# A change to a kernel

A Trainium2 kernel in raw Bass. Each change is traced through the code before it is run; then its result is given, and at the end why.

## The inputs

From the reference program:

~~~python
kernel_name = 'mk_xattn_ffn_d2_seqx_r4_e6f02d'
~~~

The reference program's inputs, by name, type and shape:

~~~text
x: float32 [64, 128, 512]
ctx_2048: float32 [64, 128, 512]
L0_ffn_w_up: float32 [1024, 512]
L0_ffn_w_down: float32 [512, 1024]
L1_ffn_workspace: float32 [16, 512]
L1_ffn_compete_w: float32 [16, 512]
L1_ffn_compete_b: float32 [16]
L1_ffn_write_w: float32 [512, 512]
L1_ffn_write_b: float32 [512]
L1_ffn_in_proj_w: float32 [1536, 512]
L1_ffn_in_proj_b: float32 [1536]
L1_ffn_out_proj_w: float32 [512, 512]
L1_ffn_out_proj_b: float32 [512]
L1_ffn_ig_w: float32 [1, 512]
L1_ffn_ig_b: float32 [1]
L1_ffn_norm_pre_w: float32 [512]
L1_ffn_norm_post_w: float32 [512]
~~~

## The kernel

This version passes the check below. Parts that the changes do not touch are left out, as marked.

~~~python
from contextlib import ExitStack
import concourse.bass as bass
from concourse import mybir
F32 = mybir.dt.float32
BF16 = mybir.dt.bfloat16
ALU = mybir.AluOpType
ACT = mybir.ActivationFunctionType
AX = mybir.AxisListType
def at_least(eng, sem, count):
    if isinstance(count, int) and count <= 0:
        return
    assert isinstance(count, int) or count.min_val >= 1
    eng.wait_ge(sem, count)
# ... lines 14 to 16 left out
    def wait_ge(self, sem, count):
        self.eng.wait_ge(sem, count)
        if not isinstance(count, int):
            self.eng.sem_inc(self.passed, 1)
# ... lines 21 to 30 left out
class Step:
    GROUPS, SLOTS = 128, 3
    def __init__(self, turn, k):
        self.turn, self.k = turn, k
    def exists(self, ahead):
        return not isinstance(self.turn, int) or 0 <= self.k + ahead < self.GROUPS
# ... lines 37 to 46 left out
    def pair(self, ahead):
        return self.turn * 3 + (self.k + ahead) // 2
# ... lines 49 to 57 left out
def attention0(nc, x, ctx, ctxT, ident, heads_out):
    B, C, M = x.shape
# ... lines 60 to 67 left out
    NB = Step.SLOTS
    SCALE = float(D) ** -0.5
    assert GROUPS == Step.GROUPS
    with ExitStack() as st:
# ... lines 72 to 83 left out
        stats = sb("stats", [128, 6], F32)
        mean_var = sb("mean_var", [128, NB, 2], F32)
        var_eps = sb("var_eps", [128, 1], F32)
        rstd = sb("rstd", [128, 1], F32)
# ... lines 88 to 102 left out
        x_loaded = [sem(f"x_loaded{i}") for i in range(NB)]
# ... lines 104 to 109 left out
        stats_done, moments_done, pool_chain = sem("stats_done"), sem("moments_done"), sem("pool_chain")
# ... lines 111 to 139 left out
            def step(s):
                if s.half(8) == 0 and s.exists(8):
                    b, i = s.batch(8), s.slot(8)
                    at_least(held, q_split_done, b - (NB - 1))
                    at_least(held, k_split_done, b - (NB - 1))
                    at_least(held, v_done, b - (NB - 1))
                    sp.dma_start(x_in[:, i, :], by_channel(x[b])).then_inc(x_loaded[i], 16)
                    sp.dma_start(c_in[:, i, :], by_channel(ctx[b])).then_inc(c_loaded[i], 16)
                    sp.dma_start(cT_in[:, i, :, :], ctxT[b].rearrange("(t p) c -> p t c", p=128)).then_inc(cT_loaded[i], 16)
                if s.half(4) == 0 and s.exists(4):
                    b, i = s.batch(4), s.slot(4)
                    held.wait_ge(q_split_done, b + 1)
                    held.wait_ge(k_split_done, b + 1)
                    at_least(held, scores_filled, (b - (NB - 1)) * (2 * SCORES))
                    for n, part in enumerate((0, 0, 1, 1, 0, 2)):
                        sp.dma_start(Q[i][n * D:(n + 1) * D, :, :], q_split[:, i, part, :]).then_inc(Q_loaded[i], 16)
                    for n, part in enumerate((0, 1, 0, 1, 2, 0)):
                        sp.dma_start(K[i][n * D:(n + 1) * D, :, :], k_split[:, i, part, :]).then_inc(K_loaded[i], 16)
# ... lines 158 to 213 left out
            def step(s):
                if s.exists(2):
                    g, p = s.group(2), s.half(2)
                    for u in range(2 * G):
                        dve.wait_ge(max_filled, g * (2 * G) + (u + 1))
                        dve.tensor_reduce(neg_max[:, p, 2 * u:2 * u + 2], max_ps[u % 2][:, :, :], AX.X, ALU.max,
                                          negate=True).then_inc(max_taken, 1)
                    dve.wait_ge(max_taken, g * (2 * G) + 2 * G)
                    at_least(dve, max_turned, g - 1)
                    dve.tensor_copy(max_parts[:, p, 0:G * NT], neg_max[:, p, :]).then_inc(max_hi_done, 1)
                    dve.wait_ge(max_hi_done, g + 1)
                    dve.tensor_tensor(max_parts[:, p, G * NT:2 * G * NT], neg_max[:, p, :], max_parts[:, p, 0:G * NT],
                                      ALU.subtract).then_inc(max_parts_done, 1)
                    dve.wait_ge(max_parts_done, g + 1)
                if s.half(7) == 0 and s.exists(7):
                    b, i = s.batch(7), s.slot(7)
                    dve.wait_ge(x_loaded[i], s.lap(7) * 16 + 16)
                    dve.bn_stats(stats[:, :], x_in[:, i, :]).then_inc(stats_done, 1)
                    at_least(dve, q_split_done, b - (NB - 1))
                    held.wait_ge(stats_done, b + 1)
                    dve.bn_aggr(mean_var[:, i, :], stats[:, :]).then_inc(moments_done, 1)
                    dve.wait_ge(moments_done, b + 1)
# ... lines 236 to 312 left out
        self.turn, self.k, self.n = turn, k, n
    def exists(self, back):
        return not isinstance(self.turn, int) or 0 <= self.k - back < self.n
# ... lines 316 to 321 left out
def pipeline(eng, n, depth, body, lead=8, ahead=0):
# ... lines 323 to 347 left out
        step = tmp.enter_context(nc.sbuf_tensor("w_step", [128, 2], F32))
        floor = tmp.enter_context(nc.sbuf_tensor("w_floor", [128, 1], F32))
        half = tmp.enter_context(nc.sbuf_tensor("w_half", [128, 1], F32))
# ... lines 351 to 399 left out
def ternary_ffn(nc, x, heads_out, recips, hadamard, ident, w_upT, w_downT, x_out):
    B, T, C = x.shape
    CK = C // 128
    I = w_upT.shape[1]
# ... lines 404 to 407 left out
    with ExitStack() as st:
# ... lines 409 to 416 left out
        stats, mean_var = sb("stats", [128, 6], F32), sb("mean_var", [128, 8, 2], F32)
        var_eps, rstd = sb("var_eps", [128, 8], F32), sb("rstd", [128, 8], F32)
# ... lines 419 to 441 left out
        x_loaded, o_loaded, r_loaded, sums_loaded, recips_stored = (
            [sem(f"{n}{i}") for i in range(4)] for n in ("x_loaded", "o_loaded", "r_loaded", "sums_loaded", "recips_stored"))
        x2_stored = [sem(f"x2_stored{i}") for i in range(2)]
        (preset, recip_done, scaled_done, x1_done, stats_done, moments_done, eps_done, rstd_done, z_done, za_done, zb_done) = map(
            sem, ("preset", "recip_done", "scaled_done", "x1_done", "stats_done", "moments_done", "eps_done", "rstd_done", "z_done", "za_done", "zb_done"))
# ... lines 447 to 481 left out
            def step(t):
                if t.exists(-2):
                    load_rows(t, -2)
                if t.exists(-4):
                    load_sums(t, -4)
                if t.exists(-3):
                    store_recips(t, -3)
                if t.exists(6):
                    b, i = t.batch(6), t.slot(6, 2)
                    held.wait_ge(x2_done, b + 1)
                    sp.dma_start(x_out[b], x2[:, i, :]).then_inc(x2_stored[i], 16)
# ... lines 493 to 751 left out
def causal_attention(nc, x, ctx, ctxT, ident, after, causal_cols, x_out):
    B, T, C = x.shape
    H, D = 16, 32
    G = 128 // D
    CK = C // 128
    SCALE = float(D) ** -0.5
    EPS = 1e-5
    with ExitStack() as st:
# ... lines 760 to 765 left out
        stats, mean_var = sb("stats", [128, 6], F32), sb("mean_var", [128, 2, 2], F32)
        var_eps, rstd, neg_half = sb("var_eps", [128, 1], F32), sb("rstd", [128, 2], F32), sb("neg_half", [128, 1], F32)
# ... lines 768 to 788 left out
        x_loaded = [sem(f"x_loaded{i}") for i in range(2)]
# ... lines 790 to 792 left out
        preset, stats_done, moments_done, eps_done, rstd_done, z_done = map(
# ... lines 794 to 809 left out
            def step(t):
                if t.exists(0):
                    b, j = t.batch(0), t.slot(0, 8)
                    at_least(held, x3_done, b - 7)
                    at_least(held, moments_done, b - 1)
                    sp.dma_start(x_in[:, j, :], x[b]).then_inc(x_loaded[t.slot(0, 2)], 16)
                    b, i = t.batch(0), t.slot(0, 2)
                    at_least(held, s_filled, (b - 1) * CK)
                    for h in range(G):
                        sp.dma_start(KD[i][h * D:(h + 1) * D, :, h, :],
                                     ctxT[b].rearrange("(c r) k -> r c k", r=128)[h * D:(h + 1) * D]).then_inc(k_loaded[i], 16)
                if t.exists(1):
                    b, i = t.batch(1), t.slot(1, 4)
                    at_least(held, oT_filled, b - 3)
                    sp.dma_start(V[i][:, :], ctx[b]).then_inc(v_loaded[i], 16)
                if t.exists(4):
                    b, i = t.batch(4), t.slot(4, 2)
                    held.wait_ge(x3_done, b + 1)
                    sp.dma_start(x_out[b], x3[:, i, :]).then_inc(x3_stored[i], 16)
# ... lines 829 to 839 left out
            def step(t):
                if t.exists(4):
                    b, i, j = t.batch(4), t.slot(4, 2), t.slot(4, 4)
                    held.wait_ge(o_sum_done, b + 1)
                    pool.tensor_tensor(o_norm[:, :].rearrange("p (h d) -> p h d", d=D), o_sum[:, i].rearrange("p (h d) -> p h d", d=D),
                                       recip[:, j].unsqueeze(2).to_broadcast([128, H, D]), ALU.mult).then_inc(o_norm_done, 1)
                    held.wait_ge(o_norm_done, b + 1)
                    at_least(held, x3_stored[i], t.lap(4, 2) * 16)
                    pool.tensor_tensor(x3[:, i, :], o_norm[:, :], x_in[:, t.slot(4, 8), :], ALU.add).then_inc(x3_done, 1)
                    held.wait_ge(x3_done, b + 1)
                if t.exists(0):
                    b, i = t.batch(0), t.slot(0, 2)
                    held.wait_ge(moments_done, b + 1)
                    pool.tensor_scalar(var_eps[:, :], mean_var[:, i, 1:2], 1.0, EPS, ALU.mult, ALU.add).then_inc(eps_done, 1)
                    held.wait_ge(eps_done, b + 1)
                    at_least(held, z_done, b - 1)
                    pool.tensor_tensor(rstd[:, i:i + 1], var_eps[:, :], neg_half[:, :], ALU.pow).then_inc(rstd_done, 1)
                    held.wait_ge(rstd_done, b + 1)
            pipeline(pool, B, 5, step)
        @block.vector
        def _(dve):
# ... lines 861 to 865 left out
            def step(t):
                for c in range(CK):
                    if t.exists(2):
# ... lines 869 to 874 left out
                        dve.tensor_scalar(bias[:, i, c * G:(c + 1) * G], neg_max[:, i, c * G:(c + 1) * G], cols[:, 0:1], SCALE,
                                          ALU.min, ALU.mult).then_inc(bias_done, 1)
                    if t.exists(4) and c == 0:
                        b, i, j = t.batch(4), t.slot(4, 2), t.slot(4, 4)
                        dve.wait_ge(masked_done, b + 1)
                        dve.scalar_tensor_tensor(total[:, j, :], masked[:, j, :], cols[:, 2:3], sums[:, j, :], ALU.mult, ALU.add).then_inc(total_done, 1)
# ... lines 881 to 892 left out
                    if t.exists(3) and c == 2:
# ... lines 894 to 897 left out
                        dve.tensor_tensor(masked_v[:, :].rearrange("p (h d) -> p h d", d=D), bank_a[:, :, :].rearrange("p c (g d) -> p (c g) d", d=D),
                                          masked[:, j].unsqueeze(2).to_broadcast([128, H, D]), ALU.mult).then_inc(masked_v_done, 1)
                    if t.exists(1) and c == 0:
                        b, i, j = t.batch(1), t.slot(1, 2), t.slot(1, 8)
                        dve.wait_ge(rstd_done, b + 1)
                        at_least(dve, qT_filled, b - 1)
                        dve.tensor_scalar(z[:, i, :], x_in[:, j, :], mean_var[:, i, 0:1], rstd[:, i:i + 1], ALU.subtract, ALU.mult).then_inc(z_done, 1)
                    if t.exists(0) and c == 1:
                        b, i, j = t.batch(0), t.slot(0, 2), t.slot(0, 8)
                        dve.wait_ge(x_loaded[i], t.lap(0, 2) * 16 + 16)
                        dve.bn_stats(stats[:, :], x_in[:, j, :]).then_inc(stats_done, 1)
                        at_least(held, z_done, b - 1)
                        held.wait_ge(stats_done, b + 1)
                        dve.bn_aggr(mean_var[:, i, :], stats[:, :]).then_inc(moments_done, 1)
            pipeline(dve, B, 5, step)
        @block.tensor
        def _(pe):
# ... lines 915 to 917 left out
            def step(t):
# ... lines 919 to 946 left out
                if t.exists(1):
                    b, i = t.batch(1), t.slot(1, 2)
                    pe.wait_ge(z_done, b + 1)
# ... lines 950 to 969 left out
        def _(act):
            act.wait_ge(const_in, 48)
            def step(t):
                for c in range(CK):
                    if t.exists(3) and c % 2 == 1:
                        b, i = t.batch(3), t.slot(3, 2)
                        act.wait_ge(pT_filled, b * CK + c + 1)
                        act.activation(PT[i][:, c * G:(c + 1) * G, :], pT_ps[1][:, :, :], ACT.Copy).then_inc(pT_odd_done, 1)
                    if t.exists(1) and c == CK - 1:
# ... lines 979 to 981 left out
                        act.activation(qT[i][:, :, :], bank_a[:, :, :], ACT.Copy).then_inc(qT_done, 1)
# ... lines 983 to 995 left out
                if t.exists(3):
# ... lines 997 to 999 left out
                    act.activation(oT[:, i], bank_b[:, :, :], ACT.Copy).then_inc(oT_done, 1)
            pipeline(act, B, 5, step)
class Unit:
    UNITS = 16
    def __init__(self, q, k, back):
        self.q, self.k = q, k - back
    def exists(self):
        return not isinstance(self.q, int) or 0 <= self.k < self.UNITS
    def n(self):
        return self.q * 4 + self.k
    def pair(self):
        return self.k % 2
    def second(self):
        return self.k % 4 >= 2
    def turn(self):
        return self.q + self.k // 4
    def eight(self):
# ... lines 1017 to 1028 stand in the diff
    S, K, H = 16, 4, 8
    D = C // H
    CK = C // 128
    NB = 8
# ... lines 1033 to 1035 left out
    with ExitStack() as st:
# ... lines 1037 to 1050 left out
        X = [sb(f"X{i}", [128, NB, C]) for i in range(2)]
# ... lines 1052 to 1054 left out
        stats, moments = sb("stats", [128, NB, 6]), sb("moments", [128, NB, 2])
        var_eps, rstd = sb("var_eps", [128, NB]), sb("rstd", [128, NB])
# ... lines 1057 to 1073 left out
        A = sb("A", [128, CK, NB, CK, 2 * S])
# ... lines 1075 to 1082 left out
        F = [ps(f"F{i}", [128, 512]) for i in range(3)]
        SC = [ps(f"SC{i}", [128, 512]) for i in range(2)]
# ... lines 1085 to 1087 left out
        x_loaded = [sem(f"x_loaded{i}") for i in range(2)]
# ... lines 1089 to 1091 left out
        (xT_filled, xT_done, x_sq_done, x_ms_done, x_r_done, lt_filled, lt_done, l_filled, lr_done, lg_filled, lg_done) = map(
            sem, ("xT_filled", "xT_done", "x_sq_done", "x_ms_done", "x_r_done", "lt_filled", "lt_done", "l_filled", "lr_done",
# ... lines 1094 to 1097 left out
        (ws_sq_done, ws_ms_done, ws_r_done, ws_done, ws_base_done, wsT_filled, wsT_done, kv_filled, kd_done, vd_done, bias_filled,
         bias_done, a_filled, a_done) = map(
            sem, ("ws_sq_done", "ws_ms_done", "ws_r_done", "ws_done", "ws_base_done", "wsT_filled", "wsT_done", "kv_filled",
                  "kd_done", "vd_done", "bias_filled", "bias_done", "a_filled", "a_done"))
# ... lines 1102 to 1106 left out
        stats_done, moments_done, eps_done, rstd_done, z_done = map(sem, ("stats_done", "moments_done", "eps_done", "rstd_done", "z_done"))
        z_part_done, z_square_done = sem("z_part_done"), sem("z_square_done")
        sp_passed, pool_passed, dve_passed = sem("sp_passed"), sem("pool_passed"), sem("dve_passed")
        block = st.enter_context(nc.Block())
# ... lines 1111 to 1117 stand in the diff
            if use >= 3:
                s, per, i = USES[use - 3]
                at_least(pe, s, u.n() * per + (i + 1))
            else:
                s, per, i = USES[use - 3 + len(USES)]
                at_least(pe, s, (u.n() - 1) * per + (i + 1))
            return F[use % 3]
        @block.sync
        def _(sp):
# ... lines 1127 to 1135 left out
            for i in range(2):
                for b in range(NB):
                    sp.dma_start(X[i][:, b, :], x[i * NB + b]).then_inc(x_loaded[i], 16)
            for dst, src in ((write_sb, write_wT), (wk_sb, wkT), (wv_sb, wvT), (wq_sb, wq), (wo_sb, out_wT)):
                sp.dma_start(dst[:, :, :], src.rearrange("(c p) n -> p c n", p=128)).then_inc(big_in, 16)
# ... lines 1141 to 1147 stand in the diff
                        sp.dma_start(x_first[:, b % 2, :], x[u.eight() * NB + b]).then_inc(x_first_loaded[b % 2], 16)
                    load_first(0)
                    load_first(1)
                    for b in range(NB):
                        held.wait_ge(out_ready, u.eight() * NB + (b + 1))
                        sp.dma_start(x_out[u.eight() * NB + b], out_sb[:, b % 2, :]).then_inc(out_stored[b % 2], 16)
                        if b + 2 < NB:
                            load_first(b + 2)
                        if not isinstance(u.q, int):
                            sp.dma_start(X[i][:, b, :], x[(u.eight() + 2) * NB + b]).then_inc(x_loaded[i], 16)
# ... lines 1158 to 1161 left out
        def _(pool):
# ... lines 1163 to 1169 left out
            def rms(sq, ms, r, ms_done, r_done, count, cols):
                pool.tensor_scalar(ms, sq, 1.0 / C, EPS, ALU.mult, ALU.add).then_inc(ms_done, 1)
# ... lines 1172 to 1178 stand in the diff
                    pool.tensor_scalar(var_eps[:, :], moments[:, :, 1], 1.0, NORM_EPS, ALU.mult, ALU.add).then_inc(eps_done, 1)
                    held.wait_ge(eps_done, e + 1)
                    at_least(held, z_done, e * NB)
                    pool.tensor_tensor(rstd[:, :], var_eps[:, :], neg_half[:, :], ALU.pow).then_inc(rstd_done, 1)
                    held.wait_ge(rstd_done, e + 1)
                    n = f.n()
                    at_least(held, x_ms_done, n)
                    pool.tensor_tensor(z_part[:, :], moments[:, :, 1], rstd[:, :], ALU.mult).then_inc(z_part_done, 1)
                    held.wait_ge(z_part_done, e + 1)
                    pool.tensor_tensor(z_square[:, :], z_part[:, :], rstd[:, :], ALU.mult).then_inc(z_square_done, 1)
                    held.wait_ge(z_square_done, e + 1)
                    at_least(held, lr_done, n)
                    pool.tensor_scalar(x_ms[:, :], z_square[:, :], 1.0, EPS, ALU.mult, ALU.add).then_inc(x_ms_done, 1)
                    held.wait_ge(x_ms_done, n + 1)
                    pool.tensor_tensor(x_r[:, :], x_ms[:, :], neg_half[:, :], ALU.pow).then_inc(x_r_done, 1)
                    held.wait_ge(x_r_done, n + 1)
                if f.exists() and f.second():
                    n = f.n()
# ... lines 1197 to 1203 stand in the diff
                        at_least(held, attT_filled, (n - 1) * 2 + (half + 1))
# ... lines 1205 to 1214 stand in the diff
                    if f.exists() and b == 5:
# ... lines 1216 to 1218 left out
                    if f.exists() and b == 6:
                        n = f.n()
                        held.wait_ge(ws_done, n + 1)
                        pool.tensor_tensor(ws_base[f.pair()][:, :], ws[f.pair()][:, :], write_b_row[:, :], ALU.add).then_inc(ws_base_done, 1)
                        held.wait_ge(ws_base_done, n + 1)
                if u.exists():
                    finish(u, NB - 1)
                    if u.second():
                        add_first(u, NB - 1)
            def add_bias(u, b):
                i, n = u.pair(), u.n()
                if b == 0:
                    at_least(held, gT_done, n * 2 + 2)
                    at_least(held, xT_done, n * NB + NB)
                    if u.second():
                        held.wait_ge(x_sq_done, u.eight() * NB + NB)
                    held.wait_ge(g_done, n * 2 + 2)
                pool.tensor_tensor(X[i][:, b, :], X[i][:, b, :], out_b_row[:, :], ALU.add).then_inc(x_biased, 1)
                held.wait_ge(x_biased, n * NB + (b + 1))
            def add_first(u, b):
                m = u.eight() * NB + b
                held.wait_ge(final_done, u.n() * NB + (b + 1))
                held.wait_ge(x_first_loaded[b % 2], (u.eight() * (NB // 2) + (b // 2 + 1)) * 16)
                pool.tensor_tensor(out_sb[:, b % 2, :], out_sb[:, b % 2, :], x_first[:, b % 2, :], ALU.add).then_inc(out_ready, 1)
                held.wait_ge(out_ready, m + 1)
            def finish(u, b):
# ... lines 1245 to 1248 left out
                if u.second() and b >= 1:
# ... lines 1250 to 1253 left out
        def _(dve):
            dve.wait_ge(small_in, 16 * (7 + 2 * NB))
            dve.wait_ge(preset, 7)
            dve.tensor_tensor(cw[:, :, 0:S], cw_in[:, :, :], pre_col[:, :].unsqueeze(2).to_broadcast([128, CK, S]), ALU.mult).then_inc(const_ready, 1)
            dve.tensor_tensor(ws_first[:, :], ws_in[:, :], write_b_row[:, :], ALU.add).then_inc(const_ready, 1)
            dve.tensor_copy(bq_wide[:, :, :], bias_cols[:, 0].unsqueeze(2).to_broadcast([128, CK, 128])).then_inc(const_ready, 1)
# ... lines 1260 to 1266 stand in the diff
                def softmax(half):
# ... lines 1268 to 1272 left out
                    dve.tensor_tensor(sc[:, half, :], SC[half][:, :], s_bias[:, half * 4:half * 4 + 4].rearrange("p b c s -> p (b c s)"),
                                      ALU.add).then_inc(sc_done, 1)
                    dve.wait_ge(sc_done, n * 2 + (half + 1))
                    dve.tensor_reduce(sc_max[:, half, :], h4(sc), AX.X, ALU.max).then_inc(sc_max_done, 1)
                    dve.wait_ge(sc_max_done, n * 2 + (half + 1))
                    dve.tensor_tensor(h4(sc), h4(sc), wide(sc_max), ALU.subtract).then_inc(sc_sub_done, 1)
                def softmax_sum(half):
                    n = u.n()
                    dve.wait_ge(sc_exp_done, n * 2 + (half + 1))
                    dve.tensor_reduce(sc_sum[:, half, :], sc_exp[:, half].rearrange("p (h s) -> p h s", s=S), AX.X, ALU.add).then_inc(sc_sum_done, 1)
# ... lines 1283 to 1285 left out
                def residual(b):
                    m = u.n() * NB + b
                    dve.wait_ge(x_biased, m + 1)
                    dve.wait_ge(xb_filled, m + 1)
                    dve.wait_ge(final_done, m) if not (isinstance(m, int) and m == 0) else None
                    dve.tensor_tensor(y[:, b % 2, :], xb_ps[b % 2][:, :], X[u.pair()][:, b, :], ALU.add).then_inc(y_done, 1)
                def final(b):
                    m = u.n() * NB + b
                    dve.wait_ge(y_r_done, m + 1)
                    if u.second():
                        at_least(dve, out_stored[b % 2], u_stores(u) * 64 + (b // 2 * 16 + 16))
                        dst = out_sb[:, b % 2, :]
                    else:
                        dst = X[u.pair()][:, b, :]
# ... lines 1300 to 1322 stand in the diff
                    softmax_sum(1)
                if f.exists():
# ... lines 1325 to 1327 left out
                    dve.tensor_tensor(lr[:, :, :].rearrange("p (q j) s -> p j q s", j=2),
                                      F[U_L % 3][:, 0:256].rearrange("p (j q s) -> p j q s", j=2, q=4)[:, :, :, 0:S],
                                      x_r[:, :].rearrange("p (q j) -> p j q", j=2).unsqueeze(3).to_broadcast([128, 2, 4, S]),
                                      ALU.mult).then_inc(lr_done, 1)
                if u.exists():
                    residual(0)
                if f.exists():
                    n = f.n()
                    held.wait_ge(lg_filled, n + 1)
                    dve.tensor_scalar(lg[:, 0:128], F[U_LG % 3][:, 0:128], cb_col[:, :], None, ALU.add).then_inc(lg_done, 1)
# ... lines 1338 to 1347 left out
                    dve.scalar_tensor_tensor(w_raw[:, :], e_top[:, :], 1.0, is_top[:, :], ALU.mult, ALU.mult, accum_out=w_sum[:, :]).then_inc(top_chain, 1)
# ... lines 1349 to 1351 left out
                    dve.tensor_scalar(w_top[:, :], w_raw[:, :], w_inv[:, :], None, ALU.mult).then_inc(w_top_done, 1)
# ... lines 1353 to 1355 left out
                if f.exists():
                    dve.wait_ge(wT_filled, f.n() + 1)
                    dve.tensor_copy(WT[:, :, 0:S], F[U_WT % 3][:, 0:128].rearrange("p (b s) -> p b s", s=S)).then_inc(wT_done, 1)
# ... lines 1359 to 1363 left out
                if f.exists():
                    for i in range(2):
# ... lines 1366 to 1368 left out
                        dve.tensor_copy(gT[:, :, i * 4:i * 4 + 4, :],
                                        F[(U_GT + i) % 3][:, :].rearrange("p (c b s) -> p c b s", c=CK, b=4)[:, :, :, 0:S]).then_inc(gT_done, 1)
# ... lines 1371 to 1373 left out
                if f.exists():
# ... lines 1375 to 1380 left out
                    dve.tensor_tensor(ws_sum[:, :], F[U_WR % 3][:, :], base[:, :], ALU.add).then_inc(ws_sum_done, 1)
                if u.exists():
                    final(4)
                    residual(5)
                if f.exists():
# ... lines 1386 to 1390 left out
                    dve.scalar_tensor_tensor(ws[f.pair()][:, :], ws_sum[:, :], ws_r[:, :], post_row[:, :], ALU.mult, ALU.mult).then_inc(ws_done, 1)
# ... lines 1392 to 1397 stand in the diff
                    at_least(dve, a_filled, n * 2 * CK)
# ... lines 1399 to 1406 stand in the diff
                    for h in range(2):
# ... lines 1408 to 1420 stand in the diff
                    pe.wait_ge(vd_done, u.n() * 2 + 2)
                    for p in range(CK):
                        last = pe.matmul(vo_ps[p * 32:(p + 1) * 32, :], vd[u.pair()][:, p, b].rearrange("p h s -> p (h s)"), wo_sb[:, p, :],
                                         start=True, stop=True)
                    last.then_inc(vo_filled, 1)
                def mix(b):
                    m = u.n() * NB + b
                    pe.wait_ge(vo_done, m + 1)
                    pe.wait_ge(attT_done, u.n() * 2 + (b // 4 + 1))
                    at_least(pe, y_done, m - 1)
                    pe.matmul(xb_ps[b % 2][:, :], attT[b // 4][:, b % 4, :], VO[b % 2][:, :], start=True, stop=True).then_inc(xb_filled, 1)
                def project(use, w_sb):
                    ft = bank(pe, f, use)
# ... lines 1434 to 1438 left out
                if u.exists():
# ... lines 1440 to 1450 stand in the diff
                    if f.second():
                        pe.wait_ge(final_done, (n - 1) * NB)
                    for b in range(NB):
                        if not f.second():
                            pe.wait_ge(z_done, f.eight() * NB + (b + 1))
                        ft = bank(pe, f, U_XT + b)
                        for c in range(CK):
                            last = pe.transpose(ft[:, c * 128:(c + 1) * 128], X[i][:, b, c * 128:(c + 1) * 128], identf[:, :])
                        last.then_inc(xT_filled, 1)
                if u.exists():
                    value_out(0)
# ... lines 1462 to 1482 left out
                if u.exists():
                    value_out(1)
                    mix(0)
                if f.exists():
                    ft = bank(pe, f, U_LG)
                    pe.wait_ge(lr_done, n + 1)
                    pe.transpose(ft[:, 0:128], lr[:, :, :].rearrange("p b s -> p (b s)"), identf[:, :]).then_inc(lg_filled, 1)
# ... lines 1490 to 1502 stand in the diff
                        ft = bank(pe, f, U_G + half)
                        for b in range(4):
# ... lines 1505 to 1511 stand in the diff
                        ft = bank(pe, f, U_GT + half)
# ... lines 1513 to 1516 left out
                if u.exists():
                    value_out(5)
                    mix(4)
                if f.exists():
                    if isinstance(n, int) and n == 0:
                        pe.wait_ge(big_in, 16 * 5)
                    ft = bank(pe, f, U_WR)
# ... lines 1524 to 1527 left out
                if u.exists():
# ... lines 1529 to 1534 stand in the diff
                    for c in range(CK):
# ... lines 1536 to 1548 stand in the diff
                    at_least(pe, y_done, (n - 1) * NB + NB - 1)
                    for p in range(CK):
                        for h in range(2):
                            r = slice(h * D, (h + 1) * D)
                            last = pe.matmul((vo_ps, xb_ps[0])[h][:, p * 128:(p + 1) * 128], bq_wide[r, p, :],
                                             kd[r, p].rearrange("p b s -> p (b s)"), start=True, stop=True)
# ... lines 1555 to 1563 stand in the diff
                                last = pe.matmul(pair[h][:, p * 128:(p + 1) * 128], wq_sb[r, p, c * 128:(c + 1) * 128],
                                                 kd[r, p].rearrange("p b s -> p (b s)"), start=True, stop=True)
                        last.then_inc(a_filled, 2)
            units(pe, step)
# ... lines 1568 to 1574 stand in the diff
                    at_least(act, xb_filled, m - 1)
                    act.activation(VO[b % 2][:, :], vo_ps[:, :], ACT.Copy).then_inc(vo_done, 1)
                def squares(b):
                    m = u.n() * NB + b
                    act.wait_ge(y_done, m + 1)
                    at_least(act, y_sq_done, m)
                    at_least(act, y_ms_done, m - 1)
                    act.activation(junk[:, :], y[:, b % 2, :], ACT.Square, accum_out=y_sq[:, b % 2:b % 2 + 1]).then_inc(y_sq_done, 1)
                if f.exists() and f.second():
                    n, i, m = f.n(), f.pair(), f.eight() * NB
                    at_least(act, x_ms_done, n)
                    at_least(act, ws_sq_done, n)
                    for b in range(NB):
                        act.wait_ge(final_done, (n - 2) * NB + (b + 1))
                        at_least(act, x_sq_done, m + b) if b > 0 else None
                        act.activation(junk2[:, :], X[i][:, b, :], ACT.Square, accum_out=x_sq[:, b:b + 1]).then_inc(x_sq_done, 1)
                if f.exists():
                    n, i = f.n(), f.pair()
                    for b in range(NB):
# ... lines 1594 to 1596 left out
                        act.activation(XT[i][:, :, b, :], F[(U_XT + b) % 3][:, :].rearrange("p (c t) -> p c t", c=CK), ACT.Copy).then_inc(xT_done, 1)
# ... lines 1598 to 1609 left out
                if f.exists():
                    act.wait_ge(lt_filled, n + 1)
                    at_least(act, l_filled, n)
                    act.activation(lt[:, :], F[U_LT % 3][:, 0:256], ACT.Copy).then_inc(lt_done, 1)
                if u.exists():
                    for half in range(2):
                        act.wait_ge(attT_filled, u.n() * 2 + (half + 1))
                        at_least(act, xb_filled, (u.n() - 1) * NB + (half * 4 + 4))
                        act.activation(attT[half][:, :, :], SC[half][:, :].rearrange("p (b t) -> p b t", b=4), ACT.Copy).then_inc(attT_done, 1)
                    values(1)
                    squares(0)
                    values(2)
                if f.exists():
                    act.wait_ge(top_chain, n * 6 + 2)
# ... lines 1624 to 1641 stand in the diff
                    at_least(act, ws_ms_done, n)
                    at_least(act, ws_sq_done, n)
                    if f.second():
                        act.wait_ge(x_sq_done, f.eight() * NB + NB)
# ... lines 1646 to 1653 stand in the diff
                    act.activation(wsT[:, :, :], F[U_WST % 3][:, :].rearrange("p (c r) -> p c r", c=CK), ACT.Copy).then_inc(wsT_done, 1)
                if u.exists():
                    squares(6)
                    squares(7)
                if f.exists():
                    act.wait_ge(bias_filled, n * 2 + 2)
                    at_least(act, sc_done, n * 2)
                    for h in range(2):
                        act.activation(s_bias[:, :, :, h * S:(h + 1) * S].rearrange("p b c s -> p c b s"),
                                       (vo_ps, xb_ps[0])[h][:, :].rearrange("p (c b s) -> p c b s", c=CK, b=NB), ACT.Copy).then_inc(bias_done, 1)
                    for c in range(CK):
                        act.wait_ge(a_filled, n * 2 * CK + (2 * c + 2))
                        if c == 0:
# ... lines 1667 to 1673 stand in the diff
    B, T, C = x.shape
# ... lines 1675 to 1680 left out
    causal_attention(nc, x2, ctx, ctxT, ident, after, causal_cols, x3)
    workspace_ffn(nc, x3, ident, workspace, compete_wT, compete_b, write_wT, write_b, wq, wkT, wvT, in_proj_cols,
                  out_wT, out_b, pre_cols, norm_post, out)
def kernel(**inputs):
# ... lines 1685 to 1690 left out
    B, T, C = x.shape
    in_w = a["L1_ffn_in_proj_w"]
    F = _np.float32
# ... lines 1694 to 1720 left out
~~~

## The check

Each version is built for the chip and then run in the instruction-level simulator with its race detector on. The run must end, and the outputs must be finite and agree with the reference within bounds. A version can fail by a data race, a semaphore race, a deadlock, NaN or inf, wrong values, a read of memory that it has not written, or a refusal by the build. The simulator fills memory that was never written with NaN and refuses most reads of bytes that still belong to an earlier tile. The race detector takes semaphore waits and drains, with what follows from them, as order. Queue order serves between TensorE's matmuls and transposes, except in the row-tile case below; on another engine it does not order a compute instruction's write after an earlier compute instruction's read, whatever the distance. It also counts as data races, when nothing orders them, two engines on one PSUM bank and 32-partition quadrant, reads included; two matmuls from different row tiles of one tiling mode into one bank and quadrant; and two Pool instructions in which different Q7 cores both read or both write the same 16 partitions, the cores being counted from each operand's start partition. A wait on an engine's compute instruction covers its earlier compute instructions. Most reads of SBUF or PSUM bytes last written under another tensor's name are refused, padding included.

## Change 1, to the kernel above

~~~diff
--- before.py
+++ after.py
@@ -1017,12 +1017,12 @@
         return self.turn() * 2 + self.pair()
 def units(eng, body):
     for k in range(2):
-        body(Unit(0, k, 0), Unit(0, k, 1))
+        body(Unit(0, k, 0), Unit(0, k, 1), Unit(0, k, -1))
     with eng.Fori(0, 3) as q:
         for k in range(2, 6):
-            body(Unit(q, k, 0), Unit(q, k, 1))
+            body(Unit(q, k, 0), Unit(q, k, 1), Unit(q, k, -1))
     for k in range(14, 17):
-        body(Unit(0, k, 0), Unit(0, k, 1))
+        body(Unit(0, k, 0), Unit(0, k, 1), Unit(0, k, -1))
 def workspace_ffn(nc, x, ident, workspace, compete_wT, compete_b, write_wT, write_b, wq, wkT, wvT, in_proj_cols,
                   out_wT, out_b, pre_cols, norm_post, x_out):
     B, T, C = x.shape
@@ -1111,7 +1111,7 @@
         USES = ([(xT_done, NB, i) for i in range(NB)] + [(lt_done, 1, 0), (lr_done, 1, 0), (lg_done, 1, 0), (wT_done, 1, 0)]
                 + [(g_done, 2, i) for i in range(2)] + [(gT_done, 2, i) for i in range(2)]
                 + [(ws_sum_done, 1, 0), (wsT_done, 1, 0), (kd_done, 1, 0), (vd_done, 2, 1)]
-                + [(a_done, 2 * CK, i) for i in (0, 1, 4, 5)])
+                + [(a_done, 2 * CK, i) for i in (2, 3, 6, 7)])
         (U_XT, U_LT, U_L, U_LG, U_WT, U_G, U_GT, U_WR, U_WST, U_K, U_V, U_A) = (0, 8, 9, 10, 11, 12, 14, 16, 17, 18, 19, 20)
         assert len(USES) % 3 == 0
         def bank(pe, u, use):
@@ -1141,7 +1141,7 @@
             held = Held(sp, sp_passed)
             for i in range(2):
                 sp.sem_inc(out_stored[i], 16)
-            def step(f, u):
+            def step(f, u, after):
                 if u.exists() and u.second():
                     i = u.pair()
                     def load_first(b):
@@ -1172,7 +1172,7 @@
                 held.wait_ge(ms_done, count)
                 pool.tensor_tensor(r, ms, neg_half[:, 0:cols], ALU.pow).then_inc(r_done, 1)
                 held.wait_ge(r_done, count)
-            def step(f, u):
+            def step(f, u, after):
                 if f.exists() and not f.second():
                     e = f.eight()
                     held.wait_ge(moments_done, e * NB + NB)
@@ -1197,7 +1197,10 @@
                     held.wait_ge(x_sq_done, f.eight() * NB + NB)
                     at_least(held, lr_done, n)
                     rms(x_sq[:, :], x_ms[:, :], x_r[:, :], x_ms_done, x_r_done, n + 1, NB)
-                if u.exists():
+                early = NB - 2 if f.exists() and f.second() else 0
+                if u.exists():
+                    for b in range(early):
+                        add_bias(u, b)
                     for half in range(2):
                         n = u.n()
                         held.wait_ge(sc_inv_done, n * 2 + (half + 1))
@@ -1205,10 +1208,10 @@
                         pool.tensor_tensor(att[:, half].rearrange("p (h s) -> p h s", s=S), sc_exp[:, half].rearrange("p (h s) -> p h s", s=S),
                                            sc_inv[:, half].unsqueeze(2).to_broadcast([128, 32, S]), ALU.mult).then_inc(att_done, 1)
                         held.wait_ge(att_done, n * 2 + (half + 1))
-                    add_bias(u, 0)
-                    add_bias(u, 1)
+                    add_bias(u, early)
+                    add_bias(u, early + 1)
                 for b in range(NB):
-                    if u.exists() and b >= 2:
+                    if u.exists() and early + 2 <= b:
                         add_bias(u, b)
                     if u.exists() and b >= 1:
                         finish(u, b - 1)
@@ -1260,7 +1263,18 @@
             dve.wait_ge(const_ready, 3)
             held = Held(dve, dve_passed)
             LINKS = 6
-            def step(f, u):
+            def moments_of(f):
+                e = f.eight()
+                dve.wait_ge(x_loaded[f.pair()], f.turn() * 128 + 128)
+                at_least(dve, z_done, e * NB)
+                at_least(dve, x_ms_done, f.n())
+                for b in range(NB):
+                    dve.bn_stats(stats[:, b, :], X[f.pair()][:, b, :]).then_inc(stats_done, 1)
+                for b in range(NB):
+                    held.wait_ge(stats_done, e * NB + (b + 1))
+                    dve.bn_aggr(moments[:, b, :], stats[:, b, :]).then_inc(moments_done, 1)
+            moments_of(Unit(0, 0, 0))
+            def step(f, u, after):
                 def link(k, ins):
                     ins.then_inc(top_chain, 1)
                     dve.wait_ge(top_chain, f.n() * LINKS + k)
@@ -1300,23 +1314,18 @@
                     dve.scalar_tensor_tensor(dst, y[:, b % 2, :], y_r[:, b % 2:b % 2 + 1], post_row[:, :], ALU.mult, ALU.mult).then_inc(final_done, 1)
                 def u_stores(u):
                     return u.turn() * 2 + u.pair()
+                def normalise(batches):
+                    dve.wait_ge(rstd_done, f.eight() + 1)
+                    for b in batches:
+                        dve.tensor_scalar(X[f.pair()][:, b, :], X[f.pair()][:, b, :], moments[:, b, 0:1], rstd[:, b:b + 1],
+                                          ALU.subtract, ALU.mult).then_inc(z_done, 1)
                 first = f.exists() and not f.second()
                 if first:
-                    e = f.eight()
-                    dve.wait_ge(x_loaded[f.pair()], f.turn() * 128 + 128)
-                    at_least(dve, z_done, e * NB)
-                    for b in range(NB):
-                        dve.bn_stats(stats[:, b, :], X[f.pair()][:, b, :]).then_inc(stats_done, 1)
-                    for b in range(NB):
-                        held.wait_ge(stats_done, e * NB + (b + 1))
-                        dve.bn_aggr(moments[:, b, :], stats[:, b, :]).then_inc(moments_done, 1)
+                    normalise(range(0, NB // 2))
                 if u.exists():
                     softmax(0)
                 if first:
-                    dve.wait_ge(rstd_done, e + 1)
-                    for b in range(NB):
-                        dve.tensor_scalar(X[f.pair()][:, b, :], X[f.pair()][:, b, :], moments[:, b, 0:1], rstd[:, b:b + 1],
-                                          ALU.subtract, ALU.mult).then_inc(z_done, 1)
+                    normalise(range(NB // 2, NB))
                 if u.exists():
                     softmax(1)
                     softmax_sum(0)
@@ -1392,6 +1401,8 @@
                 if u.exists():
                     final(5)
                     residual(6)
+                    final(6)
+                    residual(7)
                 if f.exists():
                     n = f.n()
                     dve.wait_ge(kv_filled, n * 2 + 1)
@@ -1399,8 +1410,7 @@
                     dve.tensor_tensor(kd[:, :, :, :], F[U_K % 3][:, :].rearrange("p (c b s) -> p c b s", c=CK, s=S),
                                       bias_cols[:, 1].unsqueeze(2).unsqueeze(3).to_broadcast([128, CK, NB, S]), ALU.add).then_inc(kd_done, 1)
                 if u.exists():
-                    final(6)
-                    residual(7)
+                    final(7)
                 if f.exists():
                     dve.wait_ge(kv_filled, n * 2 + 2)
                     at_least(dve, vo_filled, (n - 1) * NB)
@@ -1408,13 +1418,13 @@
                         r = slice(h * D, (h + 1) * D)
                         dve.tensor_tensor(vd[f.pair()][r, :, :, h, :], F[U_V % 3][r, :].rearrange("p (c b s) -> p c b s", c=CK, s=S),
                                           bias_cols[r, 2].unsqueeze(2).unsqueeze(3).to_broadcast([D, CK, NB, S]), ALU.add).then_inc(vd_done, 1)
-                if u.exists():
-                    final(7)
+                if after.exists() and not after.second():
+                    moments_of(after)
             units(dve, step)
         @block.tensor
         def _(pe):
             pe.wait_ge(const_ready, 3)
-            def step(f, u):
+            def step(f, u, after):
                 def value_out(b):
                     m = u.n() * NB + b
                     at_least(pe, vo_done, m)
@@ -1440,11 +1450,11 @@
                     n, i = u.n(), u.pair()
                     for half in range(2):
                         at_least(pe, attT_done, (n - 1) * 2 + (half + 1))
-                        pe.wait_ge(a_done, n * 2 * CK + 2 * CK)
-                        for b in range(half * 4, half * 4 + 4):
-                            for c in range(CK):
+                        for c in range(CK):
+                            pe.wait_ge(a_done, n * 2 * CK + (8 if c == 3 else 6))
+                            for b in range(half * 4, half * 4 + 4):
                                 last = pe.matmul(SC[half][:, b % 4 * 128:(b % 4 + 1) * 128], XT[i][:, c, b, :],
-                                                 A[:, c, b].rearrange("p c s -> p (c s)"), start=(c == 0), stop=(c == CK - 1))
+                                                 A[:, c, b].rearrange("p c s -> p (c s)"), start=(c == 0 and b % 4 == 0), stop=(c == CK - 1 and b % 4 == 3))
                         last.then_inc(sc_filled, 1)
                 if f.exists():
                     n, i = f.n(), f.pair()
@@ -1490,13 +1500,14 @@
                 if u.exists():
                     value_out(2)
                     mix(1)
+                    value_out(3)
+                    mix(2)
                 if f.exists():
                     ft = bank(pe, f, U_WT)
                     pe.wait_ge(w_top_done, n * 2 + 2)
                     pe.transpose(ft[:, 0:128], w_top[:, :], identf[:, :]).then_inc(wT_filled, 1)
                 if u.exists():
-                    value_out(3)
-                    mix(2)
+                    value_out(4)
                 if f.exists():
                     pe.wait_ge(wT_done, n + 1)
                     for half in range(2):
@@ -1505,7 +1516,6 @@
                             last = pe.matmul(ft[b * 32:(b + 1) * 32, :], WT[:, half * 4 + b, :], X[i][:, half * 4 + b, :], start=True, stop=True)
                         last.then_inc(g_filled, 1)
                 if u.exists():
-                    value_out(4)
                     mix(3)
                 if f.exists():
                     for half in range(2):
@@ -1529,6 +1539,7 @@
                     value_out(6)
                     mix(5)
                     value_out(7)
+                    mix(6)
                 if f.exists():
                     ft = bank(pe, f, U_WST)
                     pe.wait_ge(ws_done, n + 1)
@@ -1536,13 +1547,10 @@
                         last = pe.transpose(ft[:, c * 128:(c + 1) * 128], ws[i][:, c * 128:(c + 1) * 128], identf[:, :])
                     last.then_inc(wsT_filled, 1)
                 if u.exists():
-                    mix(6)
+                    mix(7)
                 if f.exists():
                     pe.wait_ge(wsT_done, n + 1)
                     project(U_K, wk_sb)
-                if u.exists():
-                    mix(7)
-                if f.exists():
                     project(U_V, wv_sb)
                     pe.wait_ge(kd_done, n + 1)
                     at_least(pe, vo_done, (n - 1) * NB + NB)
@@ -1555,9 +1563,9 @@
                     last.then_inc(bias_filled, 2)
                     at_least(pe, attT_done, (n - 1) * 2 + 2)
                     for c in range(CK):
-                        pair = SC if c % 2 else [bank(pe, f, U_A + c + h) for h in range(2)]
-                        if c == 3:
-                            pe.wait_ge(a_done, n * 2 * CK + 4)
+                        pair = [bank(pe, f, U_A + c - 1 + h) for h in range(2)] if c % 2 else SC
+                        if c == 2:
+                            pe.wait_ge(a_done, n * 2 * CK + 2)
                         for p in range(CK):
                             for h in range(2):
                                 r = slice(h * D, (h + 1) * D)
@@ -1568,7 +1576,7 @@
         @block.scalar
         def _(act):
             act.wait_ge(small_in, 16 * (7 + 2 * NB))
-            def step(f, u):
+            def step(f, u, after):
                 def values(b):
                     m = u.n() * NB + b
                     act.wait_ge(vo_filled, m + 1)
@@ -1624,18 +1632,18 @@
                     at_least(act, top_chain, (n - 1) * 6 + 6)
                     act.activation(e_top[:, :], lg[:, 0:128], ACT.Exp, bias=neg_top[:, :]).then_inc(e_top_done, 1)
                 if u.exists():
+                    values(3)
                     squares(1)
-                    values(3)
-                    squares(2)
+                    values(4)
                 if f.exists():
                     for half in range(2):
                         act.wait_ge(g_filled, n * 2 + (half + 1))
                         at_least(act, gT_filled, (n - 1) * 2 + (half + 1))
                         act.activation(g[:, half, :], F[(U_G + half) % 3][:, :], ACT.Copy).then_inc(g_done, 1)
                 if u.exists():
-                    values(4)
+                    squares(2)
+                    values(5)
                     squares(3)
-                    values(5)
                     squares(4)
                 if f.exists():
                     act.wait_ge(ws_sum_done, n + 1)
@@ -1646,8 +1654,8 @@
                     act.activation(junk2[:, :], ws_sum[:, :], ACT.Square, accum_out=ws_sq[:, :]).then_inc(ws_sq_done, 1)
                 if u.exists():
                     values(6)
+                    values(7)
                     squares(5)
-                    values(7)
                 if f.exists():
                     act.wait_ge(wsT_filled, n + 1)
                     at_least(act, kv_filled, n * 2)
@@ -1667,7 +1675,7 @@
                             at_least(act, sc_filled, n * 2)
                         for h in range(2):
                             act.activation(A[:, c, :, :, h * S:(h + 1) * S].rearrange("p b c s -> p c b s"),
-                                           (SC[h] if c % 2 else F[(U_A + c + h) % 3])[:, :].rearrange("p (c b s) -> p c b s", c=CK, b=NB), ACT.Copy).then_inc(a_done, 1)
+                                           (F[(U_A + c - 1 + h) % 3] if c % 2 else SC[h])[:, :].rearrange("p (c b s) -> p c b s", c=CK, b=NB), ACT.Copy).then_inc(a_done, 1)
             units(act, step)
 def decoder(nc, x, ctx, ctxT, ident, hadamard, after, causal_cols, w_upT, w_downT, workspace, compete_wT, compete_b,
             write_wT, write_b, wq, wkT, wvT, in_proj_cols, out_wT, out_b, pre_cols, norm_post, out):
~~~

### Trace

1. Hunks in order.
- `units`: each body gets a third Unit, `after` = Unit(q, k, -1), so its k is k+1.
- `USES`: the U_A entries change from a_done indices (0,1,4,5) to (2,3,6,7).
- SP, pool, PE and ACT steps: new signature only.
- Pool: `early`, with add_bias(0..5) hoisted before the att products when f is second.
- DVE: `moments_of` is hoisted to a prologue and to the step's end for `after`; `normalise` is split 4/4 around softmax(0).
- DVE: final(6), residual(7) and final(7) move earlier.
- PE scores: c becomes the outer loop, the a_done wait is 6 or 8, and start is only at b%4==0 of c==0.
- PE: value_out and mix move earlier. A build: even c goes to SC, odd c to F banks, with an a_done wait at c==2.
- ACT: values/squares reordered; A copies read the swapped banks.

2. Unit counts. The prologue runs k=0,1; the loop q=0..2 runs k=2..5; the tail runs k=14,15,16 with q=0. For `after` with q symbolic and k=5, the Unit has k=6, so n = 4q+6, pair 0, second() = 6%4>=2 = True, turn q+1. At k=3, after.k=4: not second, turn q+1, pair 0, eight 2q+2. At k=4, after.k=5: pair 1, eight 2q+3. Units are first for k%4 in {0,1}: 0,1,4,5,8,9,12,13. moments_of runs in the prologue for 0, at step k=0 for 1, at loop k=3,4 for 4,5 (q=0), 8,9 and 12,13. At k=1 after is 2 (second); at tail k=14 after is 15 (second), k=15 after is 16 (does not exist), k=16 after 17 (does not exist). Eight values run 0..7 once each.

3. Does `moments_of` read X before it is loaded? `dve.wait_ge(x_loaded[f.pair()], f.turn() * 128 + 128)`: 8 loads of 16 per turn. For unit 4 it needs 256 on x_loaded[0], whose second load is issued in SP's step with u second: u = unit 2, at step k=3. `sp.dma_start(X[i][:, b, :], x[(u.eight() + 2) * NB + b])` follows `held.wait_ge(out_ready, ...b+1)`. out_ready for unit 2, b=7 comes from the pool's `add_first(u, NB - 1)` at the end of step k=3, which needs final(7) of u=2. In the new DVE order final(7) comes before `moments_of(after)` in step k=3. So the wait at the end of step 3 is met by earlier work, with no cycle on DVE itself.

4. Does anyone upstream need DVE past that wait? Pool add_first(7) waits final_done and x_first_loaded; load_first(7) follows the store of b=5. `final` for second units waits out_stored, which SP's stores supply. Other engines at step 3 need DVE's vd_done, which is issued before moments_of. Nothing in step 3 needs a later DVE instruction, so the stall ends.

5. In the loop, SP reloads "if not isinstance(u.q, int)". Units in the loop: u.k = 1..4 for k=2..5, second for 2 and 3, so unit 4q+2 reloads pair 0 and unit 4q+3 pair 1. Unit 5 (`after` at k=4) needs unit 3's finals, which sit in step k=4 before moments_of. Counts: x_loaded[1] 256 for turn 1. For q=2, unit 12's load is at k=3 and unit 13's at k=4, eight()+2 = 7 at most. Counts agree.

6. Does the reload overwrite X before readers finish? X[i] of unit 2 is read by u's residual (y_done), by G matmuls and transposes of f=2 in the step before. The load waits on out_ready for b, downstream of final and y of b. In step k=3, f=3 uses pair 1. So pair 0 is not otherwise touched.

7. `at_least(dve, z_done, e * NB)`: e=1 at the end of step 0 needs 8; both normalise calls for e=0 sit in step 0, satisfied. For e=2 it needs 16, met in step 1. `at_least(dve, x_ms_done, f.n())`: unit 1 needs 1, and x_ms_done for unit 0 comes from pool step 0, after z_square. Unit 4 needs 4: pool step 3's rms for f=3 gives 4. That guards pool's reads of moments in `z_part`. Pool's x_ms for n=3 depends on x_sq_done from ACT, which waits `final_done, (n - 2) * NB + (b+1)` = unit 1's finals, past. Closed.

8. Are `stats` and `moments` rewritten safely? bn_stats for e=1 follows bn_aggr reads for e=0; moments_done at the last was waited on by pool before rstd, and DVE waited rstd_done in normalise, so those reads are ordered. DVE's own reads of moments[:, b, 0:1] and rstd in normalise are covered by `z_done` e*NB. Pool overwrites rstd after `at_least(held, z_done, e * NB)` and var_eps after moments_done e*NB+8, itself behind the previous rstd_done. Closed by those waits.

9. Pool's step f first now waits moments_done for f, which was produced at the preceding DVE step's end. rstd for the next unit could come early, yet pool writes it in its own step order. Pool step 1 comes after pool step 0's finish(u,7) work; no cycle, since normalise of unit 1 in DVE step 1 needs pool at the start of step 1, and pool's step 0 end needs step 0 DVE work only. At step 4, pool step 3's end (add_first of u=2, b 7) needs DVE final(7) of step 3. Fine.

10. Does normalise's first half now conflict with softmax ordering? It writes X[f.pair()] for f=4 at step 4 while u=3 uses pair 1. XT transposes wait z_done b+1, matching the count e*8+b+1. The write over bn_stats' earlier read of X is covered through stats_done and moments_done. Closed.

11. Pool `early` = 6 when f second, for all f in {2,3,6,7,...}; u then is {1,2,5,6,..}. At f=2, k=2, u=1: add_bias(1, 0..5) before sc_inv. Its waits: `gT_done n*2+2`, `xT_done n*NB+NB`, `g_done n*2+2` for n of u, all from the earlier step. For u second (u=2, f=3): `x_sq_done u.eight()*NB+NB` — eight of unit 2 is 0, so 8. Unit 2's squares were in step 2. All are past. Then add_bias(6), add_bias(7) in place of 0 and 1, and the loop has early+2=8 > b, so none. x_biased counts run b+1 in order. Fine.

12. Does that hoist change X readers? ACT's x_sq for f=3 (pair 1) reads X[1] after final of unit 1, while pool writes X[0] of u=2. And at f=2, u=1: X[1] is biased while f=2 reads X[0]. Different buffers.

13. The hoisted bias comes after the pool's rms for f second, which waits x_sq_done and `lr_done, n`. Both are earlier-step or early ACT work. ACT's x_sq waits `final_done, (n-2)*NB+b+1`: for n=2, unit 0's finals, done in step 1. Closed.

14. PE scores. New start flag: `start=(c == 0 and b % 4 == 0)`. The output is SC[half][:, 128 columns], 128 partitions, one bank (512 fp32 = 2 KiB). The Trainium skill states first_mm clears the bits of the whole bank in the written quadrants, and a matmul without it overwrites where the bit is clear. So c=0 with b%4=0 clears the bank, b=1..3 overwrite, c=1..3 add. The M of XT is 128, all four quadrants. Correct. The old order with start per b also worked since each b closed its group first; with c outermost a start per b would clear the other groups' bits.

15. Waits: c=0..2 wait a_done n*8+6, c==3 n*8+8. Is 6 correct for c=0..2? a_done increments by 2 per c in ACT order, so 6 covers c=0,1,2. The question is SC: A's c=2 product now lies in SC[0], SC[1], read by ACT before a_done 5 and 6. Scores write SC at c=0 after a_done 6, so those reads are done. c=3 lives in F banks. ACT's reading of F while PE writes SC uses different banks. Closed by the 6.

16. A build: c=0 writes SC (guard `at_least(pe, attT_done, (n-1)*2+2)`, ACT's last attT read of SC). The SC scores were also read by DVE's sc add, but attT came later into the same SC via transposes (attT_filled), whose waits are unprinted; attT_done implies them. c=1 writes bank(U_A+0), bank(U_A+1); c=2 writes SC after `a_done, n*8+2` (ACT read c=0 from both SC). c=3 writes bank(U_A+2), U_A+3.

17. F banks: U_A=20: uses 20,21 -> F[2],F[0]; 22,23 -> F[1],F[2]. bank(20) waits USES[17] (wsT_done or so: index 16 ws_sum, 17 wsT, 18 kd, 19 vd). bank(20): use-3=17 wsT_done; bank(21): kd_done; bank(22): USES[19] vd_done i=1, n*2+2; bank(23): USES[20] = (a_done, 8, 2) -> n*8+3. F[2]'s previous use is 20, copied as c=1,h=0, which is a_done n*8+3. Correct. Next unit's bank(0): USES[0-3+24=21] = i=3 -> (n-1)*8+4: F[0] of use 21, c=1,h=1, 4th. Bank 1: USES[22] i=6 -> 7: F[1], c=3,h=0. Bank 2: USES[23] i=7 -> 8. All match. `last.then_inc(a_filled, 2)` order c=0..3 and ACT reads matching `F[(U_A + c - 1 + h) % 3]` for odd c: c=1: 20,21; c=3: 22,23. Match.

18. A hazard: A written by ACT for c==0 is guarded by sc_filled n*2. Fine. PE queue at the next step: scores for u=n with a_done +6, then f's bank. No cycle: ACT's copies are at its step end.

19. Are row-tiled A matmuls a concern? r = h*D slices of 64 rows go to `pair[h]`, so each row tile has its own bank; SC[0]/SC[1] and the F pair are distinct. c=1 and c=3 share F[2]: c=1,h=0 writes it and c=3,h=1 writes it, different row tiles, but separated by a_done+3, which is after the c=1 fill. c=2 in SC repeats h per bank. The first c=0 in SC follows full-row attT work ordered by attT_done.

20. Bias writes to vo_ps and xb_ps[0]: `at_least(pe, vo_done,(n-1)*NB+NB)` and y_done `(n-1)*8+7`: xb_ps[0]'s last use is b=6 -> y_done of b=6 is the 7th. ACT's reads of s_bias banks: bias_done is two per unit; PE's next value_out(0) writes vo_ps with a visible wait `at_least(pe, vo_done, m)`; any bias_done wait is unprinted. The next PE step's first wait on a_done >= 6 also covers bias copies, which ACT issues earlier. Closed.

21. Interleaving PE/ACT/DVE/pool for u. PE: value_out(3), mix(2) before the WT transpose. value_out(3) waits vo_done 3 = values(2), done by ACT before e_top. mix(2) waits vo_done 3 and y_done m-1 = 1 (residual(0)). residual(0) on DVE precedes lg. Fine. value_out(4) waits vo_done 4 = values(3), now right after e_top on ACT, before squares(1). Then G needs wT_done from DVE. mix(3): y_done 2 = residual(1); value_out(5) needs values(4), which ACT has before g copies, but values(4) follows squares(1) = y_done 2, residual(1). DVE residual positions 1..4 lie partly in unprinted lines; residual(1) needs xb_filled 2 = mix(1), issued before WT; if residual(1) is before or after the wT copy no cycle appears, except squares(1) preceding g copies, which the old order had too. values(3) now waits only on vo_filled 4 and xb_filled m-1=2.

22. values(4) waits vo_filled 5 (issued before G) and `at_least(act, xb_filled, m - 1)` = 3 mixes, mix(2), before WT. Fine. values(5): vo_filled 6, xb_filled 4 = mix(3); value_out(5) follows GT on PE, GT needs g_done, which ACT has already issued. squares(2) before values(5): y_done 3, residual(2), needs mix(2) filled and final_done 2. Here final(b) needs y_r, from squares(b). residual(b) waits final_done m: y_done b+1 needs final(b-1). So residual(2) needs final(1), needing squares(1), before. OK. PE value_out(5) does not wait y. mix(4): vo_done 5, y_done 3 = residual(2). Fine.

23. WR: PE value_out(6) needs vo_done 6 = values(5), mix(5) vo_done 6, y_done 4 = residual(3) <- final(2) <- squares(2). value_out(7) needs vo_done 7 = values(6); mix(6) vo_done 7, y_done 5 = residual(4) <- final(3) <- squares(3). ACT's values(6) comes after squares(4) and after `ws_sum_done` from DVE. DVE's ws_sum comes before final(4), residual(5), so squares(4) needs residual(4), before ws_sum. PE's WR precedes. values(7): vo_filled 8, xb_filled 6 = mix(5); value_out(7) needs values(6) only. Fine.

24. mix(6) sits before the wsT transpose and needs y_done 5 (residual(4)): DVE issues it before ws_sum. mix(7) before U_K: vo_done 8 = values(7), y_done 6 = residual(5), DVE before ws_done. squares(5) on ACT before wsT copy needs residual(5) <- final(4) <- squares(4). DVE final(5), residual(6), final(6), residual(7) come before the kd wait. final(6) needs y_r 7 <- squares(6), which ACT issues after the wsT copy. wsT copy waits wsT_filled: PE after mix(6), ws_done; DVE issues ws_done before final(5). ACT then `kv_filled n*2` past. squares(6) needs residual(6), which needs mix(6), final(5) <- squares(5). No cycle. residual(7) needs mix(7), which PE issues before project(U_K). squares(7) follows; final(7) needs y_r 8, pool finish(7).

25. The pool's ordering around y: finish(b) in its loop; ws_r at b==5 and ws_base at b==6. At b==5 the pool runs finish(4), then probably ws rms (needs ACT ws_sq), at b==6 finish(5), then `ws_done, n+1`. finish(5) needs squares(5); fine. finish(4) needs squares(4), before ws_sum. Second units' add_first(b) waits final_done b+1; finish(b) with u second and b>=1 seems to run add_first(b-1) in lines left out; final(5) precedes final(6) on DVE, so finish(6) follows final(5): no dependence on kd.

26. U_K / U_V: project(U_V) is bank U_V=19 -> F[1], wait USES[16] ws_sum_done. `kd_done` wait follows. DVE: kd needs kv_filled n*2+1, final(7) then vd. final(7) on DVE now precedes the vd copy and needs squares(7) from ACT: ACT reaches squares(7) before bias copies, needing residual(7). PE's wait on this unit's vd_done, at bank(22), comes after mix(7). Fine. vd's `vo_filled (n-1)*NB` is satisfied.

27. PE mix(b) xb_ps reuse: y_done m-1 covers xb_ps[b%2]'s previous residual. VO[b%2] write by ACT waits xb_filled m-1. vo_ps reuse: vo_done m. Orders hold under any interleave; y slot reuse by residual is guarded by final_done m.

28. ACT squares writes y_sq[b%2] with y_ms_done m-1, junk with y_sq_done. Unchanged. Softmax vs SC bank: PE fills SC half 0, DVE reads; in the next f, c=0 A build guards by attT_done. DVE's sc add reading SC[0] while PE writes SC[1]: distinct banks.

29. Semaphore races: moments_done and stats_done still increment from DVE only, waits are monotone. Held's `passed` counting is kept for loop-time calls; the prologue `moments_of(Unit(0,0,0))` uses int counts, so no sem_inc. Fori bodies: the `held` state has no new balance problem visible; its resetting lines are left out.

30. Weighing. Riskiest new accesses are the SC/F swap, closed by `a_done` 6 or 8, the +2 wait and the re-indexed `USES`, and the hoisted moments reading the reloaded X, closed by `x_loaded` and the final(7) preceding it. The single start per bank gives correct sums. No fault is found in the printed lines; the residual doubt is a cycle through unprinted residual/final lines. The forecast is a pass.

Verdict before the run: it passes the check (chance of passing: 80 in 100).

### Result

The version passed the check. It also gave the right result on a Trainium2 chip.

## Why change 1 passed

A near version failed with a data race:

~~~text
PsumBankConflict: PSUM bank conflict (core 0): Activation READ(d_SC0) and the earlier PE WRITE(d_SC0) both use PSUM bank 3, partitions 0-31, and nothing orders them: the earlier instruction is PE instruction #13912 and engine Activation is only synchronized with PE instructions through #13910.
Prior Instruction I-16387 :  PE Matmult out=[dt.float32@d_SC0_set+128:[[512, 128], [1, 128]]] in=[dt.float32@d_A_set+128:[[4096, 128], [1, 128]], dt.float32@d_XT0_set+128:[[4096, 128], [1, 128]]] start_tensor_calc=False stop_tensor_calc=False tile_size=(128, 128) tile_position=(0, 0) 
[cut]
~~~

From that version to this one (the hunks that bear on the fault; one other is left out):

~~~diff
--- before.py
+++ after.py
@@ -1452,8 +1452,8 @@
                         at_least(pe, attT_done, (n - 1) * 2 + (half + 1))
                         for c in range(CK):
-                            pe.wait_ge(a_done, n * 2 * CK + 2 * c + 2)
+                            pe.wait_ge(a_done, n * 2 * CK + (8 if c == 3 else 6))
                             for b in range(half * 4, half * 4 + 4):
                                 last = pe.matmul(SC[half][:, b % 4 * 128:(b % 4 + 1) * 128], XT[i][:, c, b, :],
-                                                 A[:, c, b].rearrange("p c s -> p (c s)"), start=(c == 0 and b % 4 == 0), stop=(c == CK - 1))
+                                                 A[:, c, b].rearrange("p c s -> p (c s)"), start=(c == 0 and b % 4 == 0), stop=(c == CK - 1 and b % 4 == 3))
                         last.then_inc(sc_filled, 1)
                 if f.exists():
@@ -1564,7 +1564,7 @@
                     at_least(pe, attT_done, (n - 1) * 2 + 2)
                     for c in range(CK):
-                        pair = SC if c % 2 else [bank(pe, f, U_A + c + h) for h in range(2)]
-                        if c == 3:
-                            pe.wait_ge(a_done, n * 2 * CK + 4)
+                        pair = [bank(pe, f, U_A + c - 1 + h) for h in range(2)] if c % 2 else SC
+                        if c == 2:
+                            pe.wait_ge(a_done, n * 2 * CK + 2)
                         for p in range(CK):
                             for h in range(2):
@@ -1676,5 +1676,5 @@
                         for h in range(2):
                             act.activation(A[:, c, :, :, h * S:(h + 1) * S].rearrange("p b c s -> p c b s"),
-                                           (SC[h] if c % 2 else F[(U_A + c + h) % 3])[:, :].rearrange("p (c b s) -> p c b s", c=CK, b=NB), ACT.Copy).then_inc(a_done, 1)
+                                           (F[(U_A + c - 1 + h) % 3] if c % 2 else SC[h])[:, :].rearrange("p (c b s) -> p c b s", c=CK, b=NB), ACT.Copy).then_inc(a_done, 1)
             units(act, step)
 def decoder(nc, x, ctx, ctxT, ident, hadamard, after, causal_cols, w_upT, w_downT, workspace, compete_wT, compete_b,
~~~

The place most easily broken is the SC pair, which holds both the A products and the scores. ACT must finish copying a product out of `SC[h]` before a score matmul writes there. Two things keep this right: `pair = [bank(pe, f, U_A + c - 1 + h) for h in range(2)] if c % 2 else SC`, which leaves c=2 as the last product in SC, and `pe.wait_ge(a_done, n * 2 * CK + (8 if c == 3 else 6))`. Each c raises a_done by 2, so 6 covers both copies of c=0, 1, 2. Only c=3 is still being copied, from F banks.

The near version kept odd c in SC, so c=3 was the last there, yet waited only `2 * c + 2`, that is 2 at c=0. Its message names a PE write at `d_SC0_set+128` reading `d_A_set+128`. With a row of 4096 and 1024 per c, that is c=0, b=1, a score matmul with no start. Activation was synchronised only through #13910, likely the last A-build matmul; its read of SC0 is then likely the c=3 copy.

The rule: two engines on one bank and quadrant need an order. The message shows it, and the Trainium skill says the hardware raises a collision error rather than arbitrating.

The trace in hindsight. The forecast was right. Step 15 decided it: a_done at 6 puts ACT's last SC reads before the scores. Step 17 confirmed the matching bank guards (3, 4, 7, 8), and step 14 the single start per bank.

Step 9 has a false phrase, "pool step 0's finish(u,7) work": at k=0 u is Unit(0, 0, 1), whose k is -1, so it does not exist and no finish runs. Its conclusion is unaffected.

Step 24's place for residual(4) and step 25's "probably ws rms" rested on left-out lines. The result settles the doubt about a cycle through the unprinted residual and final lines, and step 29's about Held state.

To carry over. When a matmul consumer is let start on partial producer counts, check which producer copies still read the PSUM banks it will write, and that its first wait counts the last of those copies, not just its own operand.
